# Four graph network layers with edge attention over 6250 nodes

A Trainium2 kernel in raw Bass, and a series of changes to it. Each change is traced through the code, then its result is given.

The kernel takes 106250 edges in 104 groups of 1024 and holds the node features in SBUF as 49 tiles of 128 nodes. In `attention`, each group's source rows are fetched by indirect DMA, and VectorE, ScalarE and TensorE loop over the node tiles between the group's two `bounds`, one (group, tile) pair at a time. For each pair, VectorE masks the logits and keeps a running maximum, ScalarE adds the destination term and takes the exponential, TensorE transposes the weights and multiplies them into a two-slot PSUM sum, and VectorE rescales and accumulates it. Ordering between its engines comes from counting semaphores, most of whose thresholds follow the pair number `n` or the group number `g`, and several of them are given a starting increment so that the first pair can begin.

## The inputs

The reference program's inputs, by name, type and shape:

~~~text
x: float32 [6250, 256]
src: int32 [106250]
dst: int32 [106250]
edge_attr_64: float32 [106250, 64]
L0_gnn_W: float32 [256, 256]
L0_gnn_A: float32 [1, 576]
L1_gnn_W_in: float32 [256, 256]
L1_gnn_b_in: float32 [256]
L1_gnn_W_agg: float32 [3, 256, 256]
L1_gnn_W_self: float32 [3, 256, 256]
L1_gnn_b_hid: float32 [3, 256]
L1_gnn_W_out: float32 [256, 256]
L1_gnn_b_out: float32 [256]
L2_gnn_W_f: float32 [128, 256]
L2_gnn_W_b: float32 [128, 256]
L2_gnn_bias_param: float32 [256]
L3_gnn_W: float32 [256, 256]
~~~

## The kernel

This version passes the check below. Parts that the changes do not touch are left out, as marked.

~~~python
import concourse.bass as bass
from concourse import mybir
from contextlib import ExitStack
FP32 = mybir.dt.float32
I32 = mybir.dt.int32
BF16 = mybir.dt.bfloat16
ALU = mybir.AluOpType
ACT = mybir.ActivationFunctionType
AX = mybir.AxisListType
P = 128
N_NODES = 6250
N_EDGES = 106250
F = 256
E_DIM = 64
NT = -(-N_NODES // P)
NPAD = NT * P
LAST = N_NODES - (NT - 1) * P
J = 8
GE = P * J
NG = -(-N_EDGES // GE)
S = NG * J
EPAD = NG * GE
TAIL = N_EDGES - (NG - 1) * GE
PAD_NODE = NPAD - 1
BIG = 2.0 ** 126
H = F // 2
W0 = F + 4
C_ONE, C_SRC = F, F + 1
EPS = 1e-5
ALPHA = 0.2
def copy(eng, out, in_):
    return eng.tensor_scalar(out, in_, 1.0, None, ALU.mult)
def row_on_all(row):
    return row.rearrange("(a n) -> a n", a=1).to_broadcast([P, row.shape[0]])
def is_int(t, least):
    return isinstance(t, int) and t >= least
# ... lines 37 to 43 left out
class Kernel:
# ... lines 45 to 63 left out
    def sb(self, name, shape, dt):
        return self.ctx.enter_context(self.nc.sbuf_tensor(name, shape, dt))
    def ps(self, name, shape, dt):
        return self.ctx.enter_context(self.nc.psum_tensor(name, shape, dt))
    def sem(self, scope, name):
        if scope not in self.scopes:
            self.scopes[scope] = handles = []
            scope.callback(self.nc.all_engine_barrier)
            scope.callback(self.nc.clear_and_free_semaphores, handles)
        self.scopes[scope].append(self.nc.alloc_semaphore(name))
        return self.scopes[scope][-1]
    def dram(self, name, shape, dt):
        return self.nc.dram_tensor(name, shape, dt, kind="Internal").ap()
    def constants(self):
        nc = self.nc
        with ExitStack() as c:
# ... lines 80 to 83 left out
            iot = c.enter_context(nc.sbuf_tensor("iot", [P, P], I32))
            iob = c.enter_context(nc.sbuf_tensor("iob", [P, NT], I32))
            ion = c.enter_context(nc.sbuf_tensor("ion", [P, NT], I32))
            block = c.enter_context(nc.Block())
            @block.gpsimd
            def _(pool):
                pool.memset(self.ident[:, :], 0.0).then_inc(filled, 1)
                pool.memset(self.ones[:, :], 1.0).then_inc(filled, 1)
                pool.memset(self.before[:, :], 1.0).then_inc(filled, 1)
                pool.iota(iot[:, :], pattern=[[1, P]], base=0, channel_multiplier=0).then_inc(ids_made, 1)
                pool.iota(iob[:, :], pattern=[[-P, NT]], base=0, channel_multiplier=0).then_inc(ids_made, 1)
                pool.iota(ion[:, :], pattern=[[P, NT]], base=0, channel_multiplier=1).then_inc(ids_made, 1)
                pool.wait_ge(filled, 3)
                pool.affine_select(out=self.ident[:, :], in_=self.ident[:, :], compare_op=ALU.not_equal, fill=1.0,
                                   base=0, pattern=[[-1, P]], channel_multiplier=1).then_inc(made, 1)
                pool.affine_select(out=self.before[:, :], in_=self.before[:, :], compare_op=ALU.is_gt, fill=0.0,
                                   base=0, pattern=[[1, P]], channel_multiplier=-1).then_inc(made, 1)
                pool.wait_ge(made, 2)
            @block.vector
            def _(dve):
                dve.wait_ge(ids_made, 3)
                dve.tensor_copy(self.col[:, :], iot[:, :]).then_inc(cast, 1)
                dve.tensor_copy(self.neg_base[:, :], iob[:, :]).then_inc(cast, 1)
                dve.tensor_copy(self.node_id[:, :], ion[:, :]).then_inc(cast, 1)
                dve.tensor_copy(self.tile_no[:, :], iot[:, 0:NT]).then_inc(cast, 1)
                dve.wait_ge(cast, 4)
    def edges(self):
# ... lines 111 to 117 left out
        with ExitStack() as c:
            def sb(name, shape, dt):
                return c.enter_context(nc.sbuf_tensor(name, shape, dt))
            def sem(name):
                return self.sem(c, name)
# ... lines 123 to 137 left out
            pc = c.enter_context(nc.psum_tensor("pc", [P, 2, 256], FP32))
# ... lines 139 to 179 left out
            def _(dve):
# ... lines 181 to 196 left out
                step(dve.tensor_copy(total[:, :], pc[:, 1, 0:NT]))
                step(dve.tensor_tensor_scan(upto[:, :], ones_s[:, 0:NT], total[:, :], 0.0, ALU.mult, ALU.add))
                step(dve.tensor_tensor(start[:, :], upto[:, :], total[:, :], ALU.subtract))
                step(dve.tensor_tensor(start[:, :], start[:, :], pc[:, 0, 0:NT], ALU.add))
                step(dve.tensor_scalar(start[:, :], start[:, :], 1.0, None, ALU.subtract))
                with dve.Fori(0, NT) as b:
# ... lines 203 to 205 left out
                    tstep(dve.tensor_tensor_scan(run[:, :], ones_s[:, :], is_b[:, :], start[:, bass.ds(b, 1)],
                                                 ALU.mult, ALU.add))
                    tstep(dve.tensor_tensor(here[:, :], is_b[:, :], run[:, :], ALU.mult))
                    tstep(dve.tensor_tensor(place_f[:, :], place_f[:, :], here[:, :], ALU.add))
                step(dve.tensor_copy(place[:, :], place_f[:, :]))
                dve.wait_ge(consts, 16)
                def logits(g, q, wait, base):
                    dve.wait_ge(attr_in[q], wait)
                    astep = Chain(dve, attr_steps, base)
                    astep(dve.tensor_tensor(prod[:, :, :], at[:, q, :, :],
                                            a_e[:, None, :].to_broadcast([P, J, E_DIM]), ALU.mult))
                    dve.sem_inc(attr_free, 1)
                    astep(dve.tensor_reduce(logit_e[:, bass.ds(g, 1), :].rearrange("p g j -> p (g j)"),
# ... lines 219 to 224 left out
                logits(NG - 1, 1, 16 * ((NG - 2) // 2 + (2 if rest else 1)), 2 * (NG - 1))
            @block.tensor
            def _(pe):
                pe.wait_ge(tile_steps, NT)
                nc.tensor.matmul(pc[:, 0, 0:NT], self.before[:, :], counts[:, :], start=True, stop=True)
                nc.tensor.matmul(pc[:, 1, 0:NT], self.ones[:, :], counts[:, :], start=True, stop=True).then_inc(summed, 1)
    def ranges(self, order):
        nc = self.nc
        rec_dram = (self.rec_by_dst, self.rec_by_src)[order]
        with ExitStack() as c:
            def sb(name, shape, dt):
                return c.enter_context(nc.sbuf_tensor(f"{name}{order}", shape, dt))
            def sem(name):
                return self.sem(c, f"{name}{order}")
# ... lines 239 to 243 left out
            pT = c.enter_context(nc.psum_tensor(f"rg_pT{order}", [P, 2, P], FP32))
            pR = c.enter_context(nc.psum_tensor(f"rg_pR{order}", [1, 2, P], FP32))
# ... lines 246 to 248 left out
            def _(sp):
                sp.dma_start(rec[:, :, :, :].rearrange("p g j c -> p g (j c)"),
                             rec_dram.rearrange("(g p j) c -> p g (j c)", p=P, j=J)).then_inc(got, 16)
            @block.vector
            def _(dve):
                step = Chain(dve, steps)
                dve.wait_ge(got, 16)
                step(dve.tensor_copy(key[:, :, :], rec[:, :, :, 1 - order]))
                step(dve.tensor_reduce(ext[:, 0, :], key[:, :, :], AX.X, ALU.min))
                step(dve.tensor_reduce(ext[:, 1, :], key[:, :, :], AX.X, ALU.max))
                dve.wait_ge(turned, 1)
                step(dve.tensor_reduce(ext_t[:, 0:1], pT[0:NG, 0, :], AX.X, ALU.min))
                step(dve.tensor_reduce(ext_t[:, 1:2], pT[0:NG, 1, :], AX.X, ALU.max))
                step(dve.tensor_scalar(ext_t[:, 1:2], ext_t[:, 1:2], float(P), None, ALU.add))
                dve.wait_ge(turned, 2)
                step(dve.tensor_copy(ext_i[:, :, :], pR[:, :, 0:NG]))
                shift = P.bit_length() - 1
                dve.tensor_scalar(self.bounds[0:1, order, :, :], ext_i[:, :, :], shift, None,
                                  ALU.logical_shift_right).then_inc(found, 1)
                dve.wait_ge(found, 1)
            @block.tensor
            def _(pe):
                pe.wait_ge(steps, 3)
                nc.tensor.transpose(pT[0:NG, 0, :], ext[:, 0, :], self.ident[:, :])
                nc.tensor.transpose(pT[0:NG, 1, :], ext[:, 1, :], self.ident[:, :]).then_inc(turned, 1)
                pe.wait_ge(steps, 6)
                nc.tensor.transpose(pR[:, 0, 0:NG], ext_t[:, 0:1], self.ident[0:NG, 0:NG])
                nc.tensor.transpose(pR[:, 1, 0:NG], ext_t[:, 1:2], self.ident[0:NG, 0:NG]).then_inc(turned, 1)
    def tiles_of_group(self, eng, order, g):
        return (eng.value_load(self.bounds[0:1, order, 0, bass.ds(g, 1)], min_val=0, max_val=NT - 1),
                eng.value_load(self.bounds[0:1, order, 1, bass.ds(g, 1)], min_val=1, max_val=NT))
    def aggregate(self, name, order, table, width, acc, at, zero, count=None):
# ... lines 281 to 283 left out
        R, GS = 4, 2
        SL, LAG = 4, 2
        tw = table.shape[1]
        with ExitStack() as c:
            def sb(nm, shape, dt):
                return c.enter_context(nc.sbuf_tensor(f"{name}_{nm}", shape, dt))
            def sem(nm):
                return self.sem(c, f"{name}_{nm}")
# ... lines 292 to 296 left out
            sums = c.enter_context(nc.psum_tensor(f"{name}_sums", [P, SL * 512], FP32))
            if count is not None:
                members = c.enter_context(nc.psum_tensor(f"{name}_members", [P, SL * 512], FP32))
            rec_in = [sem(f"rec_in{s}") for s in range(R)]
            rows_in = [[sem(f"rows_in{s}_{j}") for j in range(J)] for s in range(GS)]
            rows_free = sem("rows_free")
            rec_free, rec_used = sem("rec_free"), sem("rec_used")
            pool_turns = sem("pool_turns")
            hot_ready, sums_ready, steps, zeroed, added = sem("hot_ready"), sem("sums_ready"), sem("steps"), sem("zeroed"), sem("added")
            block = c.enter_context(nc.Block())
            n_zeroed = 2 + (1 if zero else 0) + (2 if count is not None else 0)
            @block.sync
            def _(sp):
                with sp.Fori(0, NG // R) as i:
                    for s in range(R):
                        sp.wait_ge(rec_free, i * R + (s + 1))
                        sp.wait_ge(rec_used, i * R + (s + 1))
                        sp.dma_start(rec[:, s, :, :].rearrange("p j c -> p (j c)"),
                                     recs[bass.ds(i * R + s, 1), :, :].rearrange("g p x -> (g p) x")).then_inc(rec_in[s], 16)
            @block.gpsimd
            def _(pool):
                with pool.Fori(0, NG // R) as i:
                    for s in range(R):
                        q = s % GS
                        pool.wait_ge(rec_in[s], i * 16 + 16)
                        pool.wait_ge(rows_free, i * R + (s + 1))
                        pool.sem_inc(pool_turns, 1)
                        for j in range(J):
                            pool.indirect_dma_start(
                                out=rows[:, q, j, :], out_offset=None, in_=table,
                                in_offset=bass.IndirectOffsetOnAxis(ap=rec[:, s, j, order:order + 1], axis=0),
                            ).then_inc(rows_in[q][j], 16)
            @block.vector
            def _(dve):
# ... lines 331 to 337 left out
                dve.wait_ge(zeroed, n_zeroed)
                dve.sem_inc(rec_free, R)
                dve.sem_inc(added, LAG)
                dve.sem_inc(hot_ready, 1)
# ... lines 342 to 357 left out
                K = 2 if count is not None else 1
                with dve.Fori(0, NG // R) as i:
                    for s in range(R):
                        dve.wait_ge(rec_in[s], i * 16 + 16)
                        lo, hi = self.tiles_of_group(dve, order, i * R + s)
                        with dve.Fori(lo, hi) as b:
# ... lines 364 to 370 left out
                            dve.wait_ge(steps, n * K + 1)
                            dve.tensor_tensor(hot[:, bass.ds(sl * J, J), :], self.col[:, None, :].to_broadcast([P, J, P]),
                                              krel[:, :, None].to_broadcast([P, J, P]), ALU.is_equal).then_inc(hot_ready, 1)
                            dve.wait_ge(sums_ready, n + 1)
                            add_old(n, old, b_old)
# ... lines 376 to 381 left out
                            dve.reg_alu(old_slot, old_slot, SL - 1, ALU.bitwise_and)
                        dve.sem_inc(rec_free, 1)
                for r in tiles:
                    n = dve.snap(npair)
# ... lines 386 to 396 left out
                if count is not None:
                    dve.wait_ge(steps, n * K)
                dve.sem_inc(rec_free, 1)
            @block.tensor
            def _(pe):
                pe.wait_ge(zeroed, n_zeroed)
# ... lines 403 to 409 left out
                with pe.Fori(0, NG // R) as i:
                    for s in range(R):
                        q = s % GS
                        lo, hi = self.tiles_of_group(pe, order, i * R + s)
                        with pe.Fori(lo, hi) as b:
# ... lines 415 to 419 left out
                            for j in range(J):
                                pe.wait_ge(rows_in[q][j], (i * (R // GS) + (s // GS + 1)) * 16)
                                hot_j = hot[:, bass.ds(sl * J + j, 1), :].rearrange("p a n -> p (a n)")
                                for part in range(3):
                                    last = nc.tensor.matmul(out, hot_j, rows[:, q, j, part * width:(part + 1) * width],
                                                            start=(j == 0 and part == 0), stop=(j == J - 1 and part == 2))
                                if count is not None:
                                    last = nc.tensor.matmul(members[:, bass.ds(sl * 512, 1)], hot_j, one[:, :],
                                                            start=(j == 0), stop=(j == J - 1))
                            last.then_inc(sums_ready, 1)
                            pe.reg_add(npair, npair, 1)
                            pe.reg_alu(slot, npair, SL - 1, ALU.bitwise_and)
# ... lines 432 to 434 left out
    def attention(self, acc, a_dst, degree):
# ... lines 436 to 438 left out
        R, GS = 4, 2
        with ExitStack() as c:
            def sb(nm, shape, dt):
                return c.enter_context(nc.sbuf_tensor(f"at_{nm}", shape, dt))
            def ps(nm, shape):
                return c.enter_context(nc.psum_tensor(f"at_{nm}", shape, FP32))
            def sem(nm):
                return self.sem(c, f"at_{nm}")
            rec = sb("rec", [P, R, J, 2], I32)
            keys = sb("keys", [P, GS, GE], I32)
            rows = sb("rows", [P, GS, J, W0], FP32)
            moved = sb("moved", [P, GS, J, 2], I32)
            target = sb("target", [P, GS, J], I32)
            u = sb("u", [P, J], FP32)
            pen = sb("pen", [P, J, P], FP32)
            logit = sb("logit", [P, J, P], FP32)
            shifted = sb("shifted", [P, J, P], FP32)
            leaky = sb("leaky", [P, J, P], FP32)
            w = sb("w", [P, J, P], FP32)
            w_e = sb("w_e", [P, J, P], FP32)
            enters = sb("enters", [P, J, P], BF16)
            umax = sb("umax", [P, NT], FP32)
            mrun = sb("mrun", [P, NT], FP32)
            tmax = sb("tmax", [P, 1], FP32)
            lin = sb("lin", [P, 1], FP32)
            mnew = sb("mnew", [P, 1], FP32)
# ... lines 465 to 469 left out
            joined = sb("joined", [P, 1], FP32)
            u_on_nodes = ps("u_on_nodes", [P, J, P])
            w_turned = ps("w_turned", [P, J, P])
            sums = ps("sums", [P, 2 * 512])
            rec_in = [sem(f"rec_in{s}") for s in range(R)]
            rows_in = [sem(f"rows_in{s}") for s in range(GS)]
            keys_in = [sem(f"keys_in{s}") for s in range(GS)]
            sent = [sem(f"sent{s}") for s in range(GS)]
            rec_free, rows_free, keys_free = sem("rec_free"), sem("rows_free"), sem("keys_free")
            copied, zeroed, steps, u_ready, ub_ready = sem("copied"), sem("zeroed"), sem("steps"), sem("u_ready"), sem("ub_ready")
            pen_ready, logit_ready, m_ready, fell_ready = sem("pen_ready"), sem("logit_ready"), sem("m_ready"), sem("fell_ready")
            shifted_ready, leaky_ready, w_ready, keep_ready, counted = sem("shifted_ready"), sem("leaky_ready"), sem("w_ready"), sem("keep_ready"), sem("counted")
            turned, w_e_ready, sums_ready, added = sem("turned"), sem("w_e_ready"), sem("sums_ready"), sem("added")
            pool_turns, dve_turns = sem("pool_turns"), sem("dve_turns")
            block = c.enter_context(nc.Block())
            K = 7
            def limits(eng, g):
                return self.tiles_of_group(eng, 0, g)
            @block.sync
            def _(sp):
                with sp.Fori(0, NG // R) as i:
                    for s in range(R):
                        q = s % GS
                        sp.wait_ge(rec_free, i * R + (s + 1))
                        sp.dma_start(rec[:, s, :, :].rearrange("p j c -> p (j c)"),
                                     recs[bass.ds(i * R + s, 1), :, :].rearrange("g p x -> (g p) x")).then_inc(rec_in[s], 16)
                        sp.wait_ge(keys_free, i * R + (s + 1))
                        sp.dma_start(keys[:, q, :],
                                     self.key_row.rearrange("(g e) -> g e", e=GE)[bass.ds(i * R + s, 1), :]
                                     .to_broadcast([P, GE])).then_inc(keys_in[q], 16)
            @block.gpsimd
            def _(pool):
                def scatter(g, q, reused):
# ... lines 503 to 507 left out
                    pool.wait_ge(copied, g * 2 + 2)
                    pool.sem_inc(pool_turns, 1)
                    for j in range(J):
                        pool.indirect_dma_start(
# ... lines 512 to 514 left out
                def gather(g, s, q, rec_at):
                    pool.wait_ge(rec_in[s], rec_at)
                    pool.wait_ge(rows_free, g + 1)
                    pool.sem_inc(pool_turns, 1)
                    for j in range(J):
                        pool.indirect_dma_start(
# ... lines 521 to 533 left out
            def _(dve):
                dve.memset(acc[:, :, :], 0.0).then_inc(zeroed, 1)
                dve.memset(umax[:, :], -BIG).then_inc(zeroed, 1)
                dve.memset(mrun[:, :], -BIG).then_inc(zeroed, 1)
                dve.memset(degree[:, :], 0.0).then_inc(zeroed, 1)
                dve.memset(sums[:, 512:1024], 0.0).then_inc(zeroed, 1)
                dve.memset(keep_old[:, :], 1.0).then_inc(zeroed, 1)
                dve.wait_ge(zeroed, 6)
                dve.sem_inc(rec_free, R)
                dve.sem_inc(keys_free, GS)
                dve.sem_inc(logit_ready, 1)
                dve.sem_inc(leaky_ready, 1)
                dve.sem_inc(added, 1)
                npair = dve.alloc_register("at_dve_pairs")
                slot = dve.alloc_register("at_dve_slot")
                last_b = dve.alloc_register("at_dve_tile")
                dve.reg_mov(npair, 0)
                dve.reg_mov(slot, 0)
                dve.reg_mov(last_b, 0)
                def add_last(sl, b):
                    cell = acc[:, bass.ds(b, 1), 0:F].rearrange("p a w -> p (a w)")
                    return dve.scalar_tensor_tensor(cell, cell, keep_old[:, :], sums[:, bass.ds((1 - sl) * 512, F)],
                                                    ALU.mult, ALU.add)
                with dve.Fori(0, NG // R) as i:
                    for s in range(R):
                        q = s % GS
                        g = i * R + s
                        dve.wait_ge(rec_in[s], i * 16 + 16)
                        dve.wait_ge(rows_in[q], (i * (R // GS) + (s // GS + 1)) * (16 * J))
                        dve.tensor_tensor(u[:, :], rows[:, q, :, C_SRC],
                                          logit_e[:, bass.ds(g, 1), :].rearrange("p g j -> p (g j)"), ALU.add).then_inc(u_ready, 1)
                        dve.wait_ge(u_ready, g + 1)
                        dve.wait_ge(keys_in[q], (i * (R // GS) + (s // GS + 1)) * 16)
                        lo, hi = limits(dve, g)
                        with dve.Fori(lo, hi) as b:
                            n = dve.snap(npair)
                            sl = dve.snap(slot, min_val=0, max_val=1)
                            b_last = dve.snap(last_b, min_val=0, max_val=NT - 1)
                            step = Chain(dve, steps, n * K)
                            at_b = bass.ds(b, 1)
                            dve.wait_ge(counted, n + 1)
                            dve.wait_ge(logit_ready, n + 1)
                            dve.tensor_scalar(pen[:, :, :], keys[:, q, :].rearrange("p (e j) -> p j e", j=J),
                                              self.node_id[:, at_b], -BIG, ALU.not_equal, ALU.mult).then_inc(pen_ready, 1)
                            dve.wait_ge(pen_ready, n + 1)
                            dve.wait_ge(ub_ready, g + 1)
                            dve.wait_ge(shifted_ready, n + 1)
                            dve.sem_inc(dve_turns, 1)
                            dve.tensor_tensor_reduce(out=logit[:, :, :], in0=u_on_nodes[:, :, :], in1=pen[:, :, :], scale=1.0,
                                                     scalar=-BIG, op0=ALU.add, op1=ALU.max,
                                                     accum_out=tmax[:, :]).then_inc(logit_ready, 1)
                            dve.wait_ge(logit_ready, n + 2)
                            step(dve.tensor_tensor(umax[:, at_b], umax[:, at_b], tmax[:, :], ALU.max))
                            step(dve.tensor_tensor(lin[:, :], umax[:, at_b], a_dst[:, at_b], ALU.add))
                            step(dve.scalar_tensor_tensor(mnew[:, :], lin[:, :], ALPHA, lin[:, :], ALU.mult, ALU.max))
                            dve.tensor_scalar(mneg[:, :], mnew[:, :], -1.0, None, ALU.mult).then_inc(m_ready, 1)
                            dve.tensor_tensor(fell[:, :], mrun[:, at_b], mnew[:, :], ALU.subtract).then_inc(fell_ready, 1)
                            dve.wait_ge(fell_ready, n + 1)
                            step(copy(dve, mrun[:, at_b], mnew[:, :]))
                            dve.wait_ge(w_ready, n + 1)
                            dve.wait_ge(shifted_ready, n + 2)
                            dve.scalar_tensor_tensor(leaky[:, :, :], shifted[:, :, :], ALPHA, shifted[:, :, :],
                                                     ALU.mult, ALU.max).then_inc(leaky_ready, 1)
                            dve.wait_ge(sums_ready, n + 1)
                            add_last(sl, b_last).then_inc(added, 1)
                            for half in range(2):
                                dve.wait_ge(turned, n * 2 + half + 1)
                                js = slice(half * J // 2, (half + 1) * J // 2)
                                dve.tensor_copy(w_e[:, js, :], w_turned[:, js, :]).then_inc(w_e_ready, 1)
                            dve.wait_ge(keep_ready, n + 1)
                            den = acc[:, at_b, F:F + 1].rearrange("p a w -> p (a w)")
                            step(dve.scalar_tensor_tensor(den, den, keep[:, :], wsum[:, :], ALU.mult, ALU.add))
                            dve.wait_ge(added, n + 2)
                            step(dve.tensor_scalar(keep_old[:, :], keep[:, :], 1.0, None, ALU.mult))
                            dve.wait_ge(counted, n + 2)
                            step(dve.tensor_tensor(degree[:, at_b], degree[:, at_b], joined[:, :], ALU.add))
                            assert step.n == K
                            dve.reg_mov(last_b, b)
                            dve.reg_add(npair, npair, 1)
                            dve.reg_sub(slot, 1, slot)
                        dve.sem_inc(rec_free, 1)
                        dve.sem_inc(keys_free, 1)
                n = dve.snap(npair)
                sl = dve.snap(slot, min_val=0, max_val=1)
                b_last = dve.snap(last_b, min_val=0, max_val=NT - 1)
                dve.wait_ge(sums_ready, n + 1)
                add_last(sl, b_last).then_inc(added, 1)
                dve.wait_ge(added, n + 2)
                dve.sem_inc(dve_turns, 1)
            @block.scalar
            def _(act):
                act.sem_inc(shifted_ready, 1)
                act.sem_inc(w_ready, 1)
                act.sem_inc(counted, 1)
                npair = act.alloc_register("at_act_pairs")
                act.reg_mov(npair, 0)
                with act.Fori(0, NG) as g:
                    lo, hi = limits(act, g)
                    with act.Fori(lo, hi) as b:
                        n = act.snap(npair)
                        act.wait_ge(logit_ready, n + 2)
                        act.wait_ge(leaky_ready, n + 1)
                        act.activation(shifted[:, :, :], logit[:, :, :], ACT.Identity, bias=a_dst[:, bass.ds(b, 1)],
                                       scale=1.0).then_inc(shifted_ready, 1)
                        act.wait_ge(leaky_ready, n + 2)
                        act.wait_ge(m_ready, n + 1)
                        act.activation(w[:, :, :], leaky[:, :, :], ACT.Exp, bias=mneg[:, :], scale=1.0,
                                       accum_out=wsum[:, :]).then_inc(w_ready, 1)
                        act.wait_ge(fell_ready, n + 1)
                        act.activation(keep[:, :], fell[:, :], ACT.Exp).then_inc(keep_ready, 1)
                        act.wait_ge(pen_ready, n + 1)
                        act.activation(enters[:, :, :], pen[:, :, :], ACT.Identity, bias=1.0, scale=1.0 / BIG,
                                       accum_out=joined[:, :]).then_inc(counted, 1)
                        act.reg_add(npair, npair, 1)
            @block.tensor
            def _(pe):
                pe.wait_ge(zeroed, 6)
# ... lines 651 to 655 left out
                pe.reg_mov(slot, 0)
                with pe.Fori(0, NG // R) as i:
                    for s in range(R):
                        q = s % GS
                        g = i * R + s
                        lo, hi = limits(pe, g)
                        pe.wait_ge(rows_in[q], (i * (R // GS) + (s // GS + 1)) * (16 * J))
                        pe.wait_ge(u_ready, g + 1)
                        for j in range(J):
                            last = nc.tensor.transpose(u_on_nodes[:, j, :], u[:, j:j + 1].to_broadcast([P, P]), self.ident[:, :])
                        last.then_inc(ub_ready, 1)
                        with pe.Fori(lo, hi) as b:
                            n = pe.snap(npair)
                            sl = pe.snap(slot, min_val=0, max_val=1)
                            pe.wait_ge(w_ready, n + 2)
                            for j in range(J):
                                last = nc.tensor.transpose(w_turned[:, j, :], w[:, j, :], self.ident[:, :])
                                if j % (J // 2) == J // 2 - 1:
                                    last.then_inc(turned, 1)
                            pe.wait_ge(added, n + 1)
                            for j in range(J):
                                if j % (J // 2) == 0:
                                    pe.wait_ge(w_e_ready, n * 2 + (j // (J // 2) + 1))
                                last = nc.tensor.matmul(sums[:, bass.ds(sl * 512, F)], w_e[:, j, :], rows[:, q, j, 0:F],
                                                        start=(j == 0), stop=(j == J - 1))
                            last.then_inc(sums_ready, 1)
                            pe.reg_add(npair, npair, 1)
                            pe.reg_sub(slot, 1, slot)
                        pe.wait_ge(sums_ready, pe.snap(npair) + 1)
                        pe.sem_inc(rows_free, 1)
    def product(self, name, terms, vectors, finish, finish_steps, prepare=None, prepare_steps=0, bufs=(), stores=()):
        nc = self.nc
        nk = len(terms)
        with ExitStack() as c:
            def sb(nm, shape, dt):
                return c.enter_context(nc.sbuf_tensor(f"{name}_{nm}", shape, dt))
            def sem(nm):
                return self.sem(c, f"{name}_{nm}")
# ... lines 694 to 706 left out
            pT = c.enter_context(nc.psum_tensor(f"{name}_pT", [P, 2, 4, P], FP32))
            pY = c.enter_context(nc.psum_tensor(f"{name}_pY", [P, 2, 512], FP32))
# ... lines 709 to 721 left out
            def _(sp):
                for dst, src in loads:
                    sp.dma_start(dst, src).then_inc(loaded, 16)
                def body(t, s, used):
                    sp.wait_ge(finished, t + 1)
                    for rows, part in stores:
                        sp.dma_start(rows.rearrange("(b p) f -> b p f", p=P)[bass.ds(t, 1), :, :]
                                     .rearrange("b p f -> (b p) f"), part(buf, s)).then_inc(stored[s], 16)
                if stores:
                    over_tiles(sp, body)
                    for s in range(2):
                        sp.wait_ge(stored[s], 16 * len(stores) * ((NT + 1 - s) // 2))
            @block.vector
            def _(dve):
                def prep(t):
                    step = Chain(dve, psteps, t * prepare_steps)
                    prepare(dve, step, t)
                    assert step.n == prepare_steps
                    dve.sem_inc(prepared, 1)
                def body(t, s, used):
                    if prepare and not is_int(t, NT - 2):
                        prep(t + 2)
                    dve.wait_ge(y_ready, t + 1)
                    if stores and used is not None:
                        dve.wait_ge(stored[s], used * (16 * len(stores)))
                    step = Chain(dve, fsteps, t * finish_steps)
                    finish(dve, step, t, pY[:, s, 0:F], {nm: b[:, s] for nm, b in buf.items()}, vecs)
                    assert step.n == finish_steps
                    dve.sem_inc(finished, 1)
                dve.wait_ge(loaded, 16 * len(loads))
                if prepare:
                    prep(0)
                    prep(1)
                over_tiles(dve, body)
            @block.scalar
            def _(act):
                def fetch(t, s):
                    if prepare:
                        act.wait_ge(prepared, t + 1)
                    for k, (a, _) in enumerate(terms):
                        act.activation(xin[:, s, k, :], tile(a, t)[:, 0:F], ACT.Copy).then_inc(fetched, 1)
                fetch(0, 0)
                fetch(1, 1)
                def body(t, s, used):
                    act.wait_ge(turned, t + 1)
                    act.activation(xT[:, s, :, :], pT[:, s, 0:2 * nk, :], ACT.Copy).then_inc(xT_ready, 1)
                    if not is_int(t, NT - 2):
                        fetch(t + 2, s)
                over_tiles(act, body)
            @block.tensor
            def _(pe):
                def turn(t, s):
                    pe.wait_ge(fetched, (t + 1) * nk)
                    for k in range(nk):
                        for h in range(2):
                            last = nc.tensor.transpose(pT[:, s, 2 * k + h, :], xin[:, s, k, h * P:(h + 1) * P],
                                                       self.ident[:, :])
                    last.then_inc(turned, 1)
                def body(t, s, used):
                    if not is_int(t, NT - 1):
# ... lines 782 to 785 left out
                    for k in range(nk):
                        for h in range(2):
                            last = nc.tensor.matmul(pY[:, s, 0:F], xT[:, s, 2 * k + h, :], weights[k][:, h, :],
                                                    start=(k == 0 and h == 0), stop=(k == nk - 1 and h == 1))
                    last.then_inc(y_ready, 1)
                if loads:
                    pe.wait_ge(loaded, 16 * len(loads))
                turn(0, 0)
                over_tiles(pe, body)
    def statistics(self, name, combine, steps_of_tile, setup=None, setup_steps=0, vectors=()):
        nc = self.nc
        with ExitStack() as c:
            def sem(nm):
                return self.sem(c, f"{name}_{nm}")
            vecs = [c.enter_context(nc.sbuf_tensor(f"{name}_v{k}", [P, v.shape[0]], FP32)) for k, v in enumerate(vectors)]
# ... lines 801 to 803 left out
            def _(sp):
                for dst, v in zip(vecs, vectors):
                    sp.dma_start(dst[:, :], row_on_all(v)).then_inc(loaded, 16)
            @block.vector
            def _(dve):
                if vectors:
                    dve.wait_ge(loaded, 16 * len(vectors))
                step = Chain(dve, ssteps)
                if setup:
                    setup(dve, step)
                with dve.Fori(0, NT) as t:
                    step = Chain(dve, tsteps, t * (steps_of_tile + 4))
                    combine(dve, step, t, vecs)
                    self.moments(dve, step, t)
                    assert step.n == steps_of_tile + 4
        self.inverse_deviation(name)
    def moments(self, dve, step, t):
        step(copy(dve, self.xt[:, :], tile(self.x, t)))
        step(dve.bn_stats(self.bn[:, 0:6], self.xt[:, :]))
        dve.sem_inc(self.dve_turns, 1)
        step(dve.bn_aggr(self.bn[:, 6:8], self.bn[:, 0:6]))
        step(copy(dve, tile(self.moment, t), self.bn[:, 6:8]))
# ... lines 826 to 832 left out
            def _(dve):
                dve.tensor_scalar(var, var, EPS, None, ALU.add).then_inc(added, 1)
                dve.wait_ge(rooted, 1)
                dve.reciprocal(var, var).then_inc(inverted, 1)
                dve.wait_ge(inverted, 1)
            @block.scalar
            def _(act):
                act.wait_ge(added, 1)
                act.activation(var, var, ACT.Sqrt).then_inc(rooted, 1)
    def normalize(self, dve, step, t):
        x = tile(self.x, t)
        step(dve.tensor_scalar(x, x, self.moment[:, bass.ds(t, 1), 0], self.moment[:, bass.ds(t, 1), 1],
                               ALU.subtract, ALU.mult))
    def split(self, dve, step, parts, v, width):
        r = self.rest[:, 0:width]
# ... lines 848 to 851 left out
    def load_nodes(self):
        nc = self.nc
        x, w_z, w_f, w_b = (self.ins[n] for n in ("x", "L0_gnn_W", "L2_gnn_W_f", "L2_gnn_W_b"))
        with ExitStack() as c:
            wr = c.enter_context(nc.sbuf_tensor("ln_w", [P, 4, F], FP32))
            pw = c.enter_context(nc.psum_tensor("ln_pw", [P, 4, 2, P], FP32))
# ... lines 858 to 861 left out
            def _(sp):
                sp.dma_start(wr[:, 0:2, :], w_z.rearrange("(c m) k -> m c k", m=P)).then_inc(w_in, 16)
                sp.dma_start(wr[:, 2, :], w_f).then_inc(w_in, 16)
                sp.dma_start(wr[:, 3, :], w_b).then_inc(w_in, 16)
                sp.wait_ge(cleared, 1)
                sp.dma_start(self.x[:, 0:NT - 1, :], x[0:(NT - 1) * P, :].rearrange("(b p) f -> p b f", p=P)).then_inc(nodes_in, 16)
                sp.dma_start(self.x[0:LAST, NT - 1, :], x[(NT - 1) * P:N_NODES, :]).then_inc(nodes_in, 16)
                sp.wait_ge(nodes_in, 32)
            @block.vector
            def _(dve):
                dve.memset(self.x[:, NT - 1, :], 0.0).then_inc(cleared, 1)
                dve.wait_ge(turned, 1)
                for m in range(4):
                    dst = (self.w_z, self.w_fb)[m // 2]
                    dve.tensor_copy(dst[:, :, (m % 2) * P:(m % 2 + 1) * P], pw[:, m, :, :]).then_inc(kept, 1)
                dve.wait_ge(kept, 4)
            @block.tensor
            def _(pe):
                pe.wait_ge(w_in, 48)
                for m in range(4):
                    for h in range(2):
                        last = nc.tensor.transpose(pw[:, m, h, :], wr[:, m, h * P:(h + 1) * P], self.ident[:, :])
                last.then_inc(turned, 1)
    def degree_factors(self):
        nc = self.nc
        with ExitStack() as c:
            steps, rooted = (self.sem(c, f"df_{n}") for n in ("steps", "rooted"))
            safe = c.enter_context(nc.sbuf_tensor("df_safe", [P, NT], FP32))
            some = c.enter_context(nc.sbuf_tensor("df_some", [P, NT], FP32))
            block = c.enter_context(nc.Block())
            @block.vector
            def _(dve):
                step = Chain(dve, steps)
                step(dve.tensor_scalar(self.r_in[:, :], self.deg_src[:, :], 1.0, None, ALU.add))
                step(dve.tensor_scalar(self.r_out[:, :], self.deg_dst[:, :], 1.0, None, ALU.add))
                step(dve.tensor_scalar(safe[:, :], self.deg_dst[:, :], 1.0, None, ALU.max))
                step(dve.tensor_scalar(some[:, :], self.deg_dst[:, :], 0.0, None, ALU.is_gt))
                dve.wait_ge(rooted, 3)
                step(dve.reciprocal(self.r_in[:, :], self.r_in[:, :]))
                step(dve.reciprocal(self.r_out[:, :], self.r_out[:, :]))
                step(dve.reciprocal(safe[:, :], safe[:, :]))
                step(dve.tensor_tensor(self.r_dst[:, :], safe[:, :], some[:, :], ALU.mult))
                step(dve.tensor_scalar(safe[:, :], self.deg_src[:, :], 1.0, None, ALU.max))
                step(dve.reciprocal(self.mean_src[:, :], safe[:, :]))
            @block.scalar
            def _(act):
                act.wait_ge(steps, 4)
                for a in (self.r_in, self.r_out, safe):
                    act.activation(a[:, :], a[:, :], ACT.Sqrt).then_inc(rooted, 1)
    def finish_nodes(self):
        nc = self.nc
        CH = 7
# ... lines 914 to 917 left out
            def _(dve):
                with dve.Fori(0, NT) as t:
                    step = Chain(dve, steps, t)
                    self.normalize(dve, step, t)
            @block.sync
            def _(sp):
                for b in range(0, NT - CH, CH):
                    sp.wait_ge(steps, b + CH)
                    sp.dma_start(self.out[b * P:(b + CH) * P, :].rearrange("(b p) f -> p b f", p=P),
                                 self.x[:, b:b + CH, :]).then_inc(stored, 16)
                b = NT - CH
                sp.wait_ge(steps, NT)
                sp.dma_start(self.out[b * P:(NT - 1) * P, :].rearrange("(b p) f -> p b f", p=P),
                             self.x[:, b:NT - 1, :]).then_inc(stored, 16)
                sp.dma_start(self.out[(NT - 1) * P:N_NODES, :], self.x[0:LAST, NT - 1, :]).then_inc(stored, 16)
                sp.wait_ge(stored, 16 * (NT // CH + 1))
def tile(a, t):
    return a[:, bass.ds(t, 1), :].rearrange("p b f -> p (b f)")
def build(nc, ins, out):
    with ExitStack() as ctx:
# ... lines 938 to 943 left out
        k.dve_turns = ctx.enter_context(nc.semaphore("dve_turns"))
# ... lines 945 to 957 left out
        with ExitStack() as c:
            def scoped(name, shape, dt):
                return c.enter_context(nc.sbuf_tensor(name, shape, dt))
            k.rec = scoped("rec_all", [P, NG, J, 2], I32)
            k.place = scoped("place", [P, S], I32)
            k.logit_e = scoped("logit_e", [P, NG, J], FP32)
            a_dst = scoped("a_dst", [P, NT], FP32)
            k.edges()
            k.ranges(0)
            def finish_z(dve, step, t, y, buf, vec):
                z = buf["row"][:, 0:F]
                step(dve.memset(buf["row"][:, F:W0], 1.0))
                step(dve.tensor_copy(z, y))
                step(dve.tensor_tensor(k.tmp[:, :], z, vec[0][:, :], ALU.mult))
                step(dve.tensor_reduce(buf["row"][:, C_SRC:C_SRC + 1], k.tmp[:, :], AX.X, ALU.add))
                step(dve.tensor_tensor(k.tmp[:, :], z, vec[1][:, :], ALU.mult))
# ... lines 974 to 985 left out
        with ExitStack() as c:
            h = c.enter_context(nc.sbuf_tensor("h", [P, NT, F], FP32))
# ... lines 988 to 1050 left out
_INS = ['x', 'src', 'dst', 'edge_attr_64', 'L0_gnn_W', 'L0_gnn_A', 'L1_gnn_W_in', 'L1_gnn_b_in', 'L1_gnn_W_agg',
        'L1_gnn_W_self', 'L1_gnn_b_hid', 'L1_gnn_W_out', 'L1_gnn_b_out', 'L2_gnn_W_f', 'L2_gnn_W_b',
        'L2_gnn_bias_param', 'L3_gnn_W']
def kernel(**inputs):
# ... lines 1055 to 1060 left out
    for name in _INS:
        a = _np.ascontiguousarray(inputs[name])
        arrays[f"in_{name}_dram"] = a
        args[name] = nc.dram_tensor(f"in_{name}_dram", a.shape, _mybir.dt.from_np(a.dtype), kind="ExternalInput").ap()
    out = nc.dram_tensor("out_0_dram", (6250, 256), _mybir.dt.float32, kind="ExternalOutput").ap()
# ... lines 1066 to 1069 left out
~~~

## The check

Each version is built for the chip and then run in the instruction-level simulator with its race detector on. The run must end, and the outputs must be finite and agree with the reference within bounds. A version can fail by a data race (a PSUM bank conflict among them), a semaphore race, a deadlock, NaN or inf, wrong values, a read of memory that it has not written, or a refusal by the build. The simulator fills memory that was never written with NaN and refuses most reads of bytes that still belong to an earlier tile.

## Change 1, to the kernel above

~~~diff
--- before.py
+++ after.py
@@ -452,7 +452,6 @@
             u = sb("u", [P, J], FP32)
             pen = sb("pen", [P, J, P], FP32)
             logit = sb("logit", [P, J, P], FP32)
-            shifted = sb("shifted", [P, J, P], FP32)
             leaky = sb("leaky", [P, J, P], FP32)
             w = sb("w", [P, J, P], FP32)
             w_e = sb("w_e", [P, J, P], FP32)
@@ -478,9 +477,9 @@
             rec_free, rows_free, keys_free = sem("rec_free"), sem("rows_free"), sem("keys_free")
             copied, zeroed, steps, u_ready, ub_ready = sem("copied"), sem("zeroed"), sem("steps"), sem("u_ready"), sem("ub_ready")
             pen_ready, logit_ready, m_ready, fell_ready = sem("pen_ready"), sem("logit_ready"), sem("m_ready"), sem("fell_ready")
-            shifted_ready, leaky_ready, w_ready, keep_ready, counted = sem("shifted_ready"), sem("leaky_ready"), sem("w_ready"), sem("keep_ready"), sem("counted")
+            leaky_ready, w_ready, keep_ready, counted = sem("leaky_ready"), sem("w_ready"), sem("keep_ready"), sem("counted")
             turned, w_e_ready, sums_ready, added = sem("turned"), sem("w_e_ready"), sem("sums_ready"), sem("added")
-            pool_turns, dve_turns = sem("pool_turns"), sem("dve_turns")
+            pool_turns = sem("pool_turns")
             block = c.enter_context(nc.Block())
             K = 7
             def limits(eng, g):
@@ -541,8 +540,6 @@
                 dve.wait_ge(zeroed, 6)
                 dve.sem_inc(rec_free, R)
                 dve.sem_inc(keys_free, GS)
-                dve.sem_inc(logit_ready, 1)
-                dve.sem_inc(leaky_ready, 1)
                 dve.sem_inc(added, 1)
                 npair = dve.alloc_register("at_dve_pairs")
                 slot = dve.alloc_register("at_dve_slot")
@@ -577,8 +574,7 @@
                                               self.node_id[:, at_b], -BIG, ALU.not_equal, ALU.mult).then_inc(pen_ready, 1)
                             dve.wait_ge(pen_ready, n + 1)
                             dve.wait_ge(ub_ready, g + 1)
-                            dve.wait_ge(shifted_ready, n + 1)
-                            dve.sem_inc(dve_turns, 1)
+                            dve.wait_ge(leaky_ready, n + 1)
                             dve.tensor_tensor_reduce(out=logit[:, :, :], in0=u_on_nodes[:, :, :], in1=pen[:, :, :], scale=1.0,
                                                      scalar=-BIG, op0=ALU.add, op1=ALU.max,
                                                      accum_out=tmax[:, :]).then_inc(logit_ready, 1)
@@ -590,10 +586,6 @@
                             dve.tensor_tensor(fell[:, :], mrun[:, at_b], mnew[:, :], ALU.subtract).then_inc(fell_ready, 1)
                             dve.wait_ge(fell_ready, n + 1)
                             step(copy(dve, mrun[:, at_b], mnew[:, :]))
-                            dve.wait_ge(w_ready, n + 1)
-                            dve.wait_ge(shifted_ready, n + 2)
-                            dve.scalar_tensor_tensor(leaky[:, :, :], shifted[:, :, :], ALPHA, shifted[:, :, :],
-                                                     ALU.mult, ALU.max).then_inc(leaky_ready, 1)
                             dve.wait_ge(sums_ready, n + 1)
                             add_last(sl, b_last).then_inc(added, 1)
                             for half in range(2):
@@ -619,11 +611,10 @@
                 dve.wait_ge(sums_ready, n + 1)
                 add_last(sl, b_last).then_inc(added, 1)
                 dve.wait_ge(added, n + 2)
-                dve.sem_inc(dve_turns, 1)
+                dve.sem_inc(rec_free, 1)
             @block.scalar
             def _(act):
-                act.sem_inc(shifted_ready, 1)
-                act.sem_inc(w_ready, 1)
+                act.sem_inc(leaky_ready, 1)
                 act.sem_inc(counted, 1)
                 npair = act.alloc_register("at_act_pairs")
                 act.reg_mov(npair, 0)
@@ -632,9 +623,8 @@
                     with act.Fori(lo, hi) as b:
                         n = act.snap(npair)
                         act.wait_ge(logit_ready, n + 2)
-                        act.wait_ge(leaky_ready, n + 1)
-                        act.activation(shifted[:, :, :], logit[:, :, :], ACT.Identity, bias=a_dst[:, bass.ds(b, 1)],
-                                       scale=1.0).then_inc(shifted_ready, 1)
+                        act.activation(leaky[:, :, :], logit[:, :, :], ACT.Prelu, bias=a_dst[:, bass.ds(b, 1)], scale=1.0,
+                                       alpha=ALPHA).then_inc(leaky_ready, 1)
                         act.wait_ge(leaky_ready, n + 2)
                         act.wait_ge(m_ready, n + 1)
                         act.activation(w[:, :, :], leaky[:, :, :], ACT.Exp, bias=mneg[:, :], scale=1.0,
@@ -667,7 +657,7 @@
                         with pe.Fori(lo, hi) as b:
                             n = pe.snap(npair)
                             sl = pe.snap(slot, min_val=0, max_val=1)
-                            pe.wait_ge(w_ready, n + 2)
+                            pe.wait_ge(w_ready, n + 1)
                             for j in range(J):
                                 last = nc.tensor.transpose(w_turned[:, j, :], w[:, j, :], self.ident[:, :])
                                 if j % (J // 2) == J // 2 - 1:
~~~

The change replaces the `shifted` activation and VectorE's `leaky` step with one ScalarE `Prelu`, drops the semaphores `shifted_ready` and `dve_turns`, and rebases several counts. Two things are to be checked: whether every wait on `logit_ready` can be reached by the increments that remain, and whether `tensor_tensor_reduce` is still held by the waits printed before it without `dve.sem_inc(dve_turns, 1)` in between.

`dve.sem_inc(logit_ready, 1)` is deleted. It gave the head start of 1 that the thresholds `n + 1` and `n + 2` count from; the printed increment that remains is the `.then_inc(logit_ready, 1)` on `tensor_tensor_reduce`. In the first pair, n = 0, `dve.wait_ge(counted, n + 1)` is met by `act.sem_inc(counted, 1)`. Next comes `dve.wait_ge(logit_ready, n + 1)`, which asks for 1 while the count is 0. The reduce that would add 1 stands behind that wait, after `pen`, in the same VectorE stream.

VectorE therefore waits for itself. ScalarE stays at `act.wait_ge(logit_ready, n + 2)`, and TensorE stays at `pe.wait_ge(w_ready, n + 1)` for an `Exp` that follows it. The `n + 2` waits hold a second fault, since pair n's reduce now lifts the count only to n + 1; the wait before `pen` is met earlier.

At the other place, the waits on `pen_ready`, `ub_ready` and `leaky_ready` still precede the reduce in VectorE's stream, and the deleted `sem_inc` was no wait. Execution never gets that far: the kernel deadlocks.

Verdict: it deadlocks.

Result: the version deadlocked.

~~~text
DeadlockException: Deadlock detected!
simulate(): machine quiescent with 21 timeline(s) still parked — deadlock:
  Core 0: DVE waits for an instruction of its own.
  The program has branches, so an instruction said to be still to come may never run.
  Core 0: DVE is stuck at I-14245 (FusedRegOps, just before kernel.py:573): at_logit_ready (Sem120) is 0 and must be >= 1. DVE I-15144 (ISA, kernel.py:578) would add 1, but comes 4 instructions after this wait, on the same engine; 3 more instructions would add to
~~~

## Change 2, to the kernel above

~~~diff
--- before.py
+++ after.py
@@ -452,7 +452,6 @@
             u = sb("u", [P, J], FP32)
             pen = sb("pen", [P, J, P], FP32)
             logit = sb("logit", [P, J, P], FP32)
-            shifted = sb("shifted", [P, J, P], FP32)
             leaky = sb("leaky", [P, J, P], FP32)
             w = sb("w", [P, J, P], FP32)
             w_e = sb("w_e", [P, J, P], FP32)
@@ -478,7 +477,7 @@
             rec_free, rows_free, keys_free = sem("rec_free"), sem("rows_free"), sem("keys_free")
             copied, zeroed, steps, u_ready, ub_ready = sem("copied"), sem("zeroed"), sem("steps"), sem("u_ready"), sem("ub_ready")
             pen_ready, logit_ready, m_ready, fell_ready = sem("pen_ready"), sem("logit_ready"), sem("m_ready"), sem("fell_ready")
-            shifted_ready, leaky_ready, w_ready, keep_ready, counted = sem("shifted_ready"), sem("leaky_ready"), sem("w_ready"), sem("keep_ready"), sem("counted")
+            leaky_ready, w_ready, keep_ready, counted = sem("leaky_ready"), sem("w_ready"), sem("keep_ready"), sem("counted")
             turned, w_e_ready, sums_ready, added = sem("turned"), sem("w_e_ready"), sem("sums_ready"), sem("added")
             pool_turns, dve_turns = sem("pool_turns"), sem("dve_turns")
             block = c.enter_context(nc.Block())
@@ -541,8 +540,6 @@
                 dve.wait_ge(zeroed, 6)
                 dve.sem_inc(rec_free, R)
                 dve.sem_inc(keys_free, GS)
-                dve.sem_inc(logit_ready, 1)
-                dve.sem_inc(leaky_ready, 1)
                 dve.sem_inc(added, 1)
                 npair = dve.alloc_register("at_dve_pairs")
                 slot = dve.alloc_register("at_dve_slot")
@@ -577,7 +574,7 @@
                                               self.node_id[:, at_b], -BIG, ALU.not_equal, ALU.mult).then_inc(pen_ready, 1)
                             dve.wait_ge(pen_ready, n + 1)
                             dve.wait_ge(ub_ready, g + 1)
-                            dve.wait_ge(shifted_ready, n + 1)
+                            dve.wait_ge(leaky_ready, n + 1)
                             dve.sem_inc(dve_turns, 1)
                             dve.tensor_tensor_reduce(out=logit[:, :, :], in0=u_on_nodes[:, :, :], in1=pen[:, :, :], scale=1.0,
                                                      scalar=-BIG, op0=ALU.add, op1=ALU.max,
@@ -590,10 +587,6 @@
                             dve.tensor_tensor(fell[:, :], mrun[:, at_b], mnew[:, :], ALU.subtract).then_inc(fell_ready, 1)
                             dve.wait_ge(fell_ready, n + 1)
                             step(copy(dve, mrun[:, at_b], mnew[:, :]))
-                            dve.wait_ge(w_ready, n + 1)
-                            dve.wait_ge(shifted_ready, n + 2)
-                            dve.scalar_tensor_tensor(leaky[:, :, :], shifted[:, :, :], ALPHA, shifted[:, :, :],
-                                                     ALU.mult, ALU.max).then_inc(leaky_ready, 1)
                             dve.wait_ge(sums_ready, n + 1)
                             add_last(sl, b_last).then_inc(added, 1)
                             for half in range(2):
@@ -622,8 +615,7 @@
                 dve.sem_inc(dve_turns, 1)
             @block.scalar
             def _(act):
-                act.sem_inc(shifted_ready, 1)
-                act.sem_inc(w_ready, 1)
+                act.sem_inc(leaky_ready, 1)
                 act.sem_inc(counted, 1)
                 npair = act.alloc_register("at_act_pairs")
                 act.reg_mov(npair, 0)
@@ -632,9 +624,8 @@
                     with act.Fori(lo, hi) as b:
                         n = act.snap(npair)
                         act.wait_ge(logit_ready, n + 2)
-                        act.wait_ge(leaky_ready, n + 1)
-                        act.activation(shifted[:, :, :], logit[:, :, :], ACT.Identity, bias=a_dst[:, bass.ds(b, 1)],
-                                       scale=1.0).then_inc(shifted_ready, 1)
+                        act.activation(leaky[:, :, :], logit[:, :, :], ACT.Prelu, bias=a_dst[:, bass.ds(b, 1)], scale=1.0,
+                                       alpha=ALPHA).then_inc(leaky_ready, 1)
                         act.wait_ge(leaky_ready, n + 2)
                         act.wait_ge(m_ready, n + 1)
                         act.activation(w[:, :, :], leaky[:, :, :], ACT.Exp, bias=mneg[:, :], scale=1.0,
@@ -667,7 +658,7 @@
                         with pe.Fori(lo, hi) as b:
                             n = pe.snap(npair)
                             sl = pe.snap(slot, min_val=0, max_val=1)
-                            pe.wait_ge(w_ready, n + 2)
+                            pe.wait_ge(w_ready, n + 1)
                             for j in range(J):
                                 last = nc.tensor.transpose(w_turned[:, j, :], w[:, j, :], self.ident[:, :])
                                 if j % (J // 2) == J // 2 - 1:
~~~

The change has ScalarE compute `leaky` from `logit` with one `Prelu`, removing the buffer `shifted` and VectorE's `leaky` step, and moves or removes the starting increments of several semaphores. Two things are to be checked: whether VectorE's wait on `leaky_ready` keeps `logit` intact until `Prelu` has read it, and whether the thresholds on `logit_ready` match its increments from the first pair on.

`leaky_ready` now starts at 1 from `act.sem_inc(leaky_ready, 1)` and gains 1 as each `Prelu` completes. Before pair n's reduce rewrites `logit`, `dve.wait_ge(leaky_ready, n + 1)` asks for the start plus n completions, so the `Prelu` of pair n - 1 has finished reading. For n = 0 the start alone meets it. This place protects `logit`.

`logit_ready` loses `dve.sem_inc(logit_ready, 1)`, yet its thresholds are unchanged: `n + 1` before `pen`, `n + 2` after the reduce and on ScalarE. The remaining printed increment is on `tensor_tensor_reduce`. The first group has at least one pair, because `ranges` adds `float(P)` to the largest key before the shift. In that pair VectorE passes `counted` at 1 and then needs `logit_ready` at 1, with 0 posted.

The reduce lies behind this wait on the same engine, so it never issues. ScalarE waits for 2 on the same semaphore, and TensorE waits for `w_ready` at 1 from ScalarE's later `Exp`. The `n + 2` thresholds are also one too high, but VectorE stops before them. The kernel deadlocks.

Verdict: it deadlocks.

Result: the version deadlocked.

~~~text
DeadlockException: Deadlock detected!
simulate(): machine quiescent with 21 timeline(s) still parked — deadlock:
  Core 0: DVE waits for an instruction of its own.
  The program has branches, so an instruction said to be still to come may never run.
  Core 0: DVE is stuck at I-14249 (FusedRegOps, just before kernel.py:573): at_logit_ready (Sem120) is 0 and must be >= 1. DVE I-15148 (ISA, kernel.py:579) would add 1, but comes 5 instructions after this wait, on the same engine; 3 more instructions would add to
~~~

## Change 3, to the kernel above

~~~diff
--- before.py
+++ after.py
@@ -542,7 +542,6 @@
                 dve.sem_inc(rec_free, R)
                 dve.sem_inc(keys_free, GS)
                 dve.sem_inc(logit_ready, 1)
-                dve.sem_inc(leaky_ready, 1)
                 dve.sem_inc(added, 1)
                 npair = dve.alloc_register("at_dve_pairs")
                 slot = dve.alloc_register("at_dve_slot")
@@ -632,10 +631,10 @@
                     with act.Fori(lo, hi) as b:
                         n = act.snap(npair)
                         act.wait_ge(logit_ready, n + 2)
-                        act.wait_ge(leaky_ready, n + 1)
+                        act.wait_ge(leaky_ready, n)
                         act.activation(shifted[:, :, :], logit[:, :, :], ACT.Identity, bias=a_dst[:, bass.ds(b, 1)],
                                        scale=1.0).then_inc(shifted_ready, 1)
-                        act.wait_ge(leaky_ready, n + 2)
+                        act.wait_ge(leaky_ready, n + 1)
                         act.wait_ge(m_ready, n + 1)
                         act.activation(w[:, :, :], leaky[:, :, :], ACT.Exp, bias=mneg[:, :], scale=1.0,
                                        accum_out=wsum[:, :]).then_inc(w_ready, 1)
@@ -662,7 +661,8 @@
                         pe.wait_ge(rows_in[q], (i * (R // GS) + (s // GS + 1)) * (16 * J))
                         pe.wait_ge(u_ready, g + 1)
                         for j in range(J):
-                            last = nc.tensor.transpose(u_on_nodes[:, j, :], u[:, j:j + 1].to_broadcast([P, P]), self.ident[:, :])
+                            last = nc.tensor.matmul(u_on_nodes[:, j, :], u[:, j:j + 1].to_broadcast([P, P]),
+                                                    self.ident[:, :], start=True, stop=True)
                         last.then_inc(ub_ready, 1)
                         with pe.Fori(lo, hi) as b:
                             n = pe.snap(npair)
~~~

The change drops the starting increment of `leaky_ready`, lowers ScalarE's two waits on it by one, and fills `u_on_nodes` by `matmul` against `self.ident` instead of `transpose`. Two things are to be checked: whether the `matmul` leaves in `u_on_nodes` the values that the `transpose` left there, and whether each lowered `leaky_ready` wait stands for the same completed VectorE step as before.

`matmul` computes `lhsT.T @ rhs`, as the Trainium skill's TensorE page states. Here `lhsT[k, m]` is `u[k, j]` for every m and `rhs` is `self.ident`, so `out[m, n]` sums `u[k, j]` times 1.0 at k = n and 0.0 elsewhere. That is `u[n, j]` on every partition m, which is also what the transpose of the broadcast column gives. `u` is a sum of two dot products and the sentinel `BIG` is finite. Each of the eight matmuls has `start=True` and its own 128 columns, so none adds to another. They stand outside the pair loop, where every `sums` group has ended at `j == J - 1`, so clearing bits disturbs no open group.

`leaky_ready` now rises only with VectorE's `leaky` step, once per pair. Before pair n's `Identity`, a threshold of `n` stands for the steps of pairs 0 to n - 1; formerly it was n + 1 with a start of 1. Before `Exp`, `n + 1` stands for pair n's own step, formerly n + 2. At n = 0 the first wait asks for 0, and no earlier reader of `shifted` exists. Both places hold.

Verdict: it passes the check.

Result: the version passed the check.

## Change 4, to the kernel above

This one passes the check and is taken as given; later changes start from it.

~~~diff
--- before.py
+++ after.py
@@ -542,7 +542,6 @@
                 dve.sem_inc(rec_free, R)
                 dve.sem_inc(keys_free, GS)
                 dve.sem_inc(logit_ready, 1)
-                dve.sem_inc(leaky_ready, 1)
                 dve.sem_inc(added, 1)
                 npair = dve.alloc_register("at_dve_pairs")
                 slot = dve.alloc_register("at_dve_slot")
@@ -632,10 +631,10 @@
                     with act.Fori(lo, hi) as b:
                         n = act.snap(npair)
                         act.wait_ge(logit_ready, n + 2)
-                        act.wait_ge(leaky_ready, n + 1)
+                        act.wait_ge(leaky_ready, n)
                         act.activation(shifted[:, :, :], logit[:, :, :], ACT.Identity, bias=a_dst[:, bass.ds(b, 1)],
                                        scale=1.0).then_inc(shifted_ready, 1)
-                        act.wait_ge(leaky_ready, n + 2)
+                        act.wait_ge(leaky_ready, n + 1)
                         act.wait_ge(m_ready, n + 1)
                         act.activation(w[:, :, :], leaky[:, :, :], ACT.Exp, bias=mneg[:, :], scale=1.0,
                                        accum_out=wsum[:, :]).then_inc(w_ready, 1)
~~~

## Change 5, on top of change 4

~~~diff
--- before.py
+++ after.py
@@ -563,6 +563,7 @@
                                           logit_e[:, bass.ds(g, 1), :].rearrange("p g j -> p (g j)"), ALU.add).then_inc(u_ready, 1)
                         dve.wait_ge(u_ready, g + 1)
                         dve.wait_ge(keys_in[q], (i * (R // GS) + (s // GS + 1)) * 16)
+                        dve.wait_ge(ub_ready, g + 1)
                         lo, hi = limits(dve, g)
                         with dve.Fori(lo, hi) as b:
                             n = dve.snap(npair)
~~~

The change adds a VectorE wait for `ub_ready` to reach `g + 1` once per group, before the tile limits are loaded and the pair loop starts. Two things are to be checked: whether TensorE can reach that group's `ub_ready` increment without any VectorE work placed after the new wait, and whether `ub_ready` rises exactly once per group, whatever the number of pairs.

TensorE's transposes into `u_on_nodes` follow two waits: the same `rows_in[q]` threshold that VectorE has already passed, and `u_ready` at `g + 1`, which VectorE raises and itself awaits above the new line. Before them TensorE must finish group g - 1. Its last pair n there needs `w_ready` at n + 2, `w_e_ready` at 2n + 2 and `added` at n + 1. VectorE left that pair only after `counted` reached n + 2, which ScalarE posts behind the pair's `Exp`. VectorE also issued both `w_e` copies there, and the start plus n `add_last` steps of pairs 0 to n - 1 supply `added`. The wait on `sums_ready` that closes group g - 1 is for TensorE's own matmuls. None of this lies after the new wait. `pen`, the VectorE write between the new wait and the old one, is no input of these transposes.

`last.then_inc(ub_ready, 1)` stands after the loop over the eight `j` and before `with pe.Fori(lo, hi) as b:`. It therefore fires once per group, 104 times in all, and the count is `g + 1` after group g whatever the trip count. The wait can always be reached, and it asks for exactly what the pair loop already asked for.

Verdict: it passes the check.

Result: the version passed the check.
